# A change to a kernel

A Trainium2 kernel in Tile for eight cores. Each change is traced through the code before it is run; then its result is given, and at the end why.

## The inputs

From the reference program:

~~~python
kernel_name = 'mk_macaron_d1_jaxref_r4_9fc58e'
_drawn_inputs = setup_float32
def setup_float32(seed: int=0):
    np.random.seed(seed)
    _w = jnp.asarray
    def _L0_attn_setup():
        import math
        import jax, jax.numpy as jnp
        import numpy as np
        N_HEAD = 16
        X_INT = -100.0
        Y_INT = 1.0
        POWER = 2
        DIVISOR = 1000.0
        def polymax(x):
            m = Y_INT / X_INT
            lin_cond = (x >= X_INT) & (x <= 0)
            x_lin = jnp.where(lin_cond, x, 0.0)
            lin = jnp.where(lin_cond, m * x_lin + Y_INT, 0.0)
            pos_cond = x > 0
            x_pos = jnp.where(pos_cond, x, 0.0)
            poly = jnp.where(pos_cond, x_pos ** POWER + Y_INT, 0.0)
            return (poly + lin) / DIVISOR
        key = jax.random.key(0)
        k1, k2, k3 = jax.random.split(key, 3)
        B, T, C = (2, 512, 256)
        x = jax.random.normal(k1, (B, T, C), dtype=jnp.float32)
        W_attn = jax.random.normal(k2, (C, 3 * C), dtype=jnp.float32) * (1.0 / math.sqrt(C))
        W_proj = jax.random.normal(k3, (C, C), dtype=jnp.float32) * (1.0 / math.sqrt(C))
        return {'x': x, 'W_attn': W_attn, 'W_proj': W_proj}
    _L0_attn_in = _L0_attn_setup()
    def _L0_ffn_setup():
        import jax, jax.numpy as jnp
        import numpy as np
        key = jax.random.key(0)
        k1, k2, k3, k4, k5 = jax.random.split(key, 5)
        d_in, d_out, r = (256, 256, 32)
        x = jax.random.normal(k1, (8, 2048, d_in), dtype=jnp.float32)
        W = jax.random.normal(k2, (d_out, d_in), dtype=jnp.float32) * (1.0 / np.sqrt(d_in))
        b = jax.random.normal(k3, (d_out,), dtype=jnp.float32) * 0.01
        V_r = jax.random.normal(k4, (d_in, r), dtype=jnp.float32) * (1.0 / np.sqrt(d_in))
        C = jax.random.normal(k5, (d_out, r), dtype=jnp.float32) * (1.0 / np.sqrt(r))
        return {'x': x, 'W': W, 'b': b, 'V_r': V_r, 'C': C}
    _L0_ffn_in = _L0_ffn_setup()
    _d = {'L0_attn_x': _L0_attn_in['x'], 'L0_attn_W_attn': _L0_attn_in['W_attn'], 'L0_attn_W_proj': _L0_attn_in['W_proj'], 'L0_ffn_W': _L0_ffn_in['W'], 'L0_ffn_b': _L0_ffn_in['b'], 'L0_ffn_V_r': _L0_ffn_in['V_r'], 'L0_ffn_C': _L0_ffn_in['C']}
    _x0 = _d['L0_attn_x']
    _d['L0_attn_x'] = jax.random.normal(jax.random.fold_in(jax.random.key(0), 1), (4, 2048, 256), dtype=_x0.dtype)
    del _x0
    return _d
def setup_float32(seed=0):
    import zlib
    import numpy as np
    out = dict(_drawn_inputs(seed))
    spreads = {}
    factors = {'L0_ffn_b': 6.456}
    for name, (base, spread) in spreads.items():
        noise = np.random.default_rng([zlib.crc32(name.encode()), seed]).standard_normal(out[name].shape)
        drawn = base * np.exp(spread * noise) if base else spread * noise
        out[name] = jnp.asarray(drawn.astype(out[name].dtype))
    for name, factor in factors.items():
        out[name] = (out[name] * factor).astype(out[name].dtype)
    return out
def setup_inputs():
    return {k: jnp.asarray(v).astype(jnp.bfloat16) for k, v in setup_float32(0).items()}
~~~

## The kernel

This version passes the check below.

~~~python
import concourse.bass as bass
from concourse import mybir
BF = mybir.dt.bfloat16
F32 = mybir.dt.float32
ALU = mybir.AluOpType
AF = mybir.ActivationFunctionType
ET = mybir.EngineType
P = 128
H = 64
NCH = 8
EPS = 1e-5
GROUPS = [list(range(8))]
QS = 25.0
def input_shard_spec():
    return {"L0_attn_x": (("core_a", "core_b"), None, None)}
def kernel(tc, ins, outs):
    nc = tc.nc
    with tc.sbuf_pool(name="const", bufs=1) as cp:
        bufs = dict(
            ev=[cp.tile([P, 8, 512], BF, name=f"ev{g}") for g in range(4)],
            every=[cp.tile([P, 8, 256], BF, name=f"every{c}") for c in range(NCH)],
        )
        with tc.collective(replica_groups=GROUPS, sems=12,
                           shared_outs=[t[:] for t in bufs["ev"] + bufs["every"]]) as cc:
            body(tc, nc, ins, outs, cp, bufs, cc)
def body(tc, nc, ins, outs, cp, bufs, cc):
    x_in = ins["L0_attn_x"]
    w_attn = ins["L0_attn_W_attn"]
    w_proj = ins["L0_attn_W_proj"]
    w_ffn = ins["L0_ffn_W"]
    b_ffn = ins["L0_ffn_b"]
    v_r = ins["L0_ffn_V_r"]
    c_r = ins["L0_ffn_C"]
    out = outs[0]
    nc.scalar.preload_act_table_set("sqrt_and_others")
    w_sb = cp.tile([P, 2, 256], BF, name="w_sb")
    nc.sync.dma_start(out=w_sb[:], in_=w_ffn[:, :].rearrange("(a p) d -> p a d", p=P))
    vr_sb = cp.tile([P, 2, 32], BF, name="vr_sb")
    nc.sync.dma_start(out=vr_sb[:], in_=v_r[:, :].rearrange("(a p) r -> p a r", p=P))
    pid = nc.sync.partition_id()
    half = pid % 2
    peer = nc.s_assert_within(pid + 1 - 2 * half, 0, 7)
    xv = x_in[:, :, :].rearrange("b (c four p) d -> (b four) p c d", four=4, p=H)
    x_own = cp.tile([P, NCH, 256], BF, name="x_own")
    for g in range(4):
        s = slice(2 * g, 2 * g + 2)
        nc.sync.dma_start(out=x_own[0:H, s, :], in_=xv[bass.ds(half, 1), :, s, :].rearrange("o p c d -> (o p) c d"))
        nc.sync.dma_start(out=x_own[H:P, s, :], in_=xv[bass.ds(3 - half, 1), :, s, :].rearrange("o p c d -> (o p) c d"))
    c_sb = cp.tile([P, 2, 32], BF, name="c_sb")
    nc.scalar.dma_start(out=c_sb[:], in_=c_r[:, :].rearrange("(a p) r -> p a r", p=P))
    b_sb = cp.tile([1, 256], BF, name="b_sb")
    nc.scalar.dma_start(out=b_sb[:], in_=b_ffn[:].rearrange("(o d) -> o d", o=1))
    wkv = cp.tile([P, 2, 512], BF, name="wkv")
    nc.scalar.dma_start(out=wkv[:], in_=w_attn[:, 256:768].rearrange("(a p) d -> p a d", p=P))
    wq_raw = cp.tile([P, 2, 256], BF, name="wq_raw")
    nc.scalar.dma_start(out=wq_raw[:], in_=w_attn[:, 0:256].rearrange("(a p) d -> p a d", p=P))
    ident = cp.tile([P, P], BF, name="ident")
    ones_row = cp.tile([1, P], BF, name="ones_row")
    eps_t = cp.tile([P, 1], F32, name="eps_t")
    gtab = cp.tile([P, 2], F32, name="gtab")
    gate = cp.tile([P, 1], F32, name="gate")
    wp = cp.tile([P, 4, 256], BF, name="wp")
    wq = cp.tile([P, 2, 4, P], BF, name="wq")
    wk = cp.tile([P, 2, 4, P], BF, name="wk")
    aug = cp.tile([P, 4], F32, name="aug")
    aug1 = cp.tile([P, 1], F32, name="aug1")
    bdm = cp.tile([P, 4], F32, name="bdm")
    mlo = cp.tile([P, 1], F32, name="mlo")
    mhi = cp.tile([P, 1], F32, name="mhi")
    glo = cp.tile([P, 1], F32, name="glo")
    ghi = cp.tile([P, 1], F32, name="ghi")
    cmask = cp.tile([P, 2, 4, H], F32, name="cmask")
    nmask = cp.tile([P, 2, 4, H], F32, name="nmask")
    kT = cp.tile([P, 4, 16, P], BF, name="kT")
    qT = cp.tile([P, 4, NCH, P], BF, name="qT")
    kn = cp.tile([P, 4, 16, 32], BF, name="kn")
    vn = cp.tile([P, 16, 256], BF, name="vn")
    x1o = cp.tile([P, NCH, 256], BF, name="x1o")
    sbd = cp.tile([P, NCH, 2, 4, 4, 32], BF, name="sbd")
    U = cp.tile([P, 16, 4, 16], F32, name="U")
    weff = cp.tile([P, 2, 256], BF, name="weff")
    bh = cp.tile([1, 256], BF, name="bh")
    xT1 = [cp.tile([P, 2, 256], BF, name=f"xh2T{g}") for g in range(4)]
    XT = [cp.tile([P, 2, 2, 2, P], BF, name=f"XT{g}") for g in range(4)]
    load = {"act": 0.0, "dve": 0.0, "pool": 0.0}
    with tc.manual_schedule(engines={ET.PE, ET.Activation, ET.DVE, ET.Pool}):
        nc.gpsimd.memset(ident[:].bitcast(F32), 0.0)
        nc.gpsimd.affine_select(out=ident[:], in_=ident[:], pattern=[[-1, P]], compare_op=ALU.not_equal,
                                fill=1.0, base=0, channel_multiplier=1)
        nc.vector.memset(gtab[:, 0:1], 0.0)
        nc.vector.memset(gtab[:, 1:2], 1.0)
        nc.sync.dma_start(out=gate[:], in_=gtab[:, bass.ds(half, 1)])
        nc.vector.memset(eps_t[:], EPS)
        nc.vector.memset(ones_row[:], 1.0)
        nc.vector.memset(mlo[:], 0.0)
        nc.vector.memset(mlo[0:H, :], 1.0)
        nc.vector.memset(wp[:].bitcast(F32), 0.0)
        for hh in range(4):
            nc.sync.dma_start(
                out=wp[32 * hh : 32 * hh + 16, :, :],
                in_=w_proj[:, :].rearrange("(hg hh e) d -> hh e hg d", hg=4, hh=4)[hh],
            )
        nc.vector.memset(wq[:].bitcast(F32), 0.0)
        nc.vector.memset(wk[:].bitcast(F32), 0.0)
        nc.vector.memset(U[:, 0], 0.0)
        def consts_pool():
            nc.gpsimd.memset(aug[:], 0.0)
            nc.gpsimd.affine_select(out=aug[:], in_=aug[:], pattern=[[-32, 4]], compare_op=ALU.not_equal,
                                    fill=1.0, base=-16, channel_multiplier=1)
            nc.gpsimd.memset(bdm[:], -1.0)
            nc.gpsimd.affine_select(out=bdm[:], in_=bdm[:], pattern=[[-32, 4]], compare_op=ALU.is_ge,
                                    fill=0.0, base=0, channel_multiplier=1)
            nc.gpsimd.affine_select(out=bdm[:], in_=bdm[:], pattern=[[32, 4]], compare_op=ALU.is_ge,
                                    fill=0.0, base=31, channel_multiplier=-1)
            for a in range(2):
                nc.gpsimd.tensor_scalar(
                    out=wk[:, a].rearrange("p g (h r) -> p g h r", r=32)[:, :, :, 0:16],
                    in0=wkv[:, a, 0:256].rearrange("p (g h r) -> p g h r", g=4, h=4),
                    scalar1=1.0, scalar2=0.0, op0=ALU.mult, op1=ALU.add)
                nc.gpsimd.tensor_scalar(
                    out=wq[:, a].rearrange("p g (h r) -> p g h r", r=32)[:, :, :, 0:16],
                    in0=wq_raw[:, a].rearrange("p (g h r) -> p g h r", g=4, h=4),
                    scalar1=QS, scalar2=0.0, op0=ALU.mult, op1=ALU.add)
        def consts_pool2():
            nc.gpsimd.memset(kn[:].bitcast(F32)[:, :, :, 8:16], 0.0)
            nc.gpsimd.memset(kn[:, :, :, 16:17], 1.0)
            nc.gpsimd.memset(cmask[:], 1.0)
            nc.gpsimd.affine_select(out=cmask[0:H, 0], in_=cmask[0:H, 0], pattern=[[0, 4], [1, H]], compare_op=ALU.is_ge,
                                    fill=0.0, base=0, channel_multiplier=-1)
            nc.gpsimd.affine_select(out=cmask[:, 1], in_=cmask[:, 1], pattern=[[0, 4], [1, H]], compare_op=ALU.is_ge,
                                    fill=0.0, base=H, channel_multiplier=-1)
            nc.gpsimd.memset(sbd[:].bitcast(F32).rearrange("p c w g h r -> p (c w g h) r")[:, :, 8:16], 0.0)
        def rstd_a(pool, mv, n, tag):
            sd = pool.tile([P, n, 1], F32, name=f"sd_{tag}", tag=f"sd_{tag}")
            nc.scalar.activation(sd[:], mv[:, :, 1:2], AF.Sqrt, bias=eps_t[:])
            return sd
        def rstd_b(pool, mv, sd, n, tag):
            rs = pool.tile([P, n, 1], F32, name=f"rs_{tag}", tag=f"rs_{tag}")
            nc.vector.reciprocal(rs[:], sd[:])
            nm = pool.tile([P, n, 1], F32, name=f"nm_{tag}", tag=f"nm_{tag}")
            nc.vector.scalar_tensor_tensor(out=nm[:], in0=mv[:, :, 0:1], scalar=-1.0, in1=rs[:],
                                           op0=ALU.mult, op1=ALU.mult)
            return rs, nm
        kmap = [0, 1, 2, 3]
        def proj_steps(g, psum):
            steps = []
            def kv_step(u, w):
                b = 4 * g + 2 * u + w
                st = {}
                def pe():
                    st["p"] = ps = psum()
                    for k in range(2):
                        nc.tensor.matmul(ps[:], XT[g][:, k, u, w, :], wkv[:, k, :], start=(k == 0), stop=(k == 1))
                def ev():
                    ps = st["p"]
                    nc.scalar.copy(kn[:, 2 * u + w, :, 0:16], ps[:, 0:256].rearrange("p (h r) -> p h r", h=16))
                    if load["act"] + 0.264 < load["dve"] + 0.331:
                        nc.scalar.copy(vn[:, b, :], ps[:, 256:512])
                        load["act"] += 0.264
                    else:
                        nc.vector.tensor_copy(out=vn[:, b, :], in_=ps[:, 256:512])
                        load["dve"] += 0.331
                    load["act"] += 0.264
                return pe, ev
            def k_step(hg):
                st = {}
                def pe():
                    st["p"] = ps = psum()
                    for k in range(2):
                        nc.tensor.matmul(ps[:], wk[:, k, hg, :], XT[g][:, k].rearrange("p c w i -> p (c w i)"),
                                         start=(k == 0), stop=(k == 1))
                def ev():
                    dst = kT[:, hg, 4 * g : 4 * g + 4, :].rearrange("p b i -> p (b i)")
                    if load["act"] + 0.478 < load["dve"] + 0.598:
                        nc.scalar.copy(dst, st["p"][:])
                        load["act"] += 0.478
                    else:
                        nc.vector.tensor_copy(out=dst, in_=st["p"][:])
                        load["dve"] += 0.598
                return pe, ev
            def q_step(hp):
                st = {}
                def pe():
                    st["p"] = ps = psum()
                    for u in range(2):
                        for k in range(2):
                            nc.tensor.matmul(ps[:, 256 * u : 256 * u + 256], wq[:, k, 2 * hp + u, :], xT1[g][:, k, :],
                                             start=(k == 0), stop=(k == 1), skip_group_check=True)
                def ev():
                    qd = qT[:, 2 * hp : 2 * hp + 2, 2 * g : 2 * g + 2, :].rearrange("p u c i -> p u (c i)")
                    qs = st["p"][:].rearrange("p (u i) -> p u i", u=2)
                    if load["act"] + 0.57 < load["dve"] + 0.6:
                        nc.scalar.activation(qd, qs, AF.Identity, bias=aug1[:])
                        load["act"] += 0.57
                    else:
                        nc.vector.tensor_scalar(out=qd, in0=qs, scalar1=aug1[:], scalar2=None, op0=ALU.add)
                        load["dve"] += 0.6
                return pe, ev
            def state_step(u):
                c = 2 * g + u
                st = {}
                def pe():
                    st["p"] = ps = psum()
                    for w in range(2 if c < NCH - 1 else 1):
                        for hg in range(4):
                            for hh in range(4):
                                h = 4 * hg + hh
                                o = w * 64 + hg * 16
                                nc.tensor.matmul(ps[32 * hh : 32 * hh + 32, o : o + 16], kn[:, 2 * u + w, h, :],
                                                 vn[:, 2 * c + w, 16 * h : 16 * h + 16], start=True, stop=True,
                                                 skip_group_check=True)
                def ev():
                    sp = st["p"][:, 0:128].rearrange("p (w g r) -> p w g r", w=2, g=4)
                    for w in range(2 if c < NCH - 1 else 1):
                        b = 2 * c + w
                        nc.vector.tensor_tensor(out=U[:, b + 1], in0=sp[:, w], in1=U[:, b], op=ALU.add)
                    nc.gpsimd.tensor_tensor(
                        sbd[:, c].rearrange("p w g h r -> p (w g) h r")[:, :, :, 0:16],
                        U[:, 2 * c : 2 * c + 2].rearrange("p w g r -> p (w g) r").unsqueeze(2).to_broadcast([P, 8, 4, 16]),
                        bdm[:].unsqueeze(1).unsqueeze(3).to_broadcast([P, 8, 4, 16]), ALU.mult)
                    load["dve"] += 0.27
                    load["pool"] += 1.0
                return pe, ev
            for u in range(2):
                for w in range(2):
                    steps.append(kv_step(u, w))
            steps += [k_step(hg) for hg in range(4)]
            steps += [q_step(0), q_step(1), state_step(0), state_step(1)]
            return steps
        with tc.sbuf_pool(name="small", bufs=2) as small:
            with tc.sbuf_pool(name="p1", bufs=4) as wp1, tc.psum_pool(name="ps1", bufs=2) as ps1:
                T = [dict() for _ in range(NCH)]
                mv1 = {}
                sd1 = {}
                rn1 = {}
                def weights():
                    nc.scalar.mul(bh[:], b_sb[:], 0.5)
                    rt = ps1.tile([P, 512], BF, name="rt", tag="T")
                    vrT = cp.tile([32, 512], BF, name="vrT")
                    for a in range(2):
                        nc.tensor.transpose(rt[0:32, a * P : a * P + P], vr_sb[:, a, :], ident[:])
                        nc.tensor.transpose(rt[0:32, 256 + a * P : 256 + a * P + P], c_sb[:, a, :], ident[:])
                    nc.scalar.copy(vrT[:], rt[0:32, :])
                    for k in range(2):
                        wps = ps1.tile([P, 256], F32, name="wps", tag="X", bufs=3)
                        for ob in range(2):
                            nc.tensor.matmul(wps[:, ob * P : ob * P + P], w_sb[:, ob, k * P : k * P + P], ident[:],
                                             start=(ob == 0), stop=False, skip_group_check=True)
                        nc.tensor.matmul(wps[:], vrT[:, k * P : k * P + P], vrT[:, 256:512], start=False, stop=True,
                                         skip_group_check=True)
                        nc.scalar.mul(weff[:, k, :], wps[:], 0.5)
                def bn1(t):
                    g = t // 2
                    if t % 2 == 0:
                        mv1[g] = wp1.tile([P, 2, 2], F32, name="mv1")
                    st = wp1.tile([P, 6], F32, name="st")
                    nc.vector.bn_stats(st[:], x_own[:, t, :])
                    nc.vector.bn_aggr(mv1[g][:, t % 2, :], st[:])
                    if t % 2 == 1:
                        sd1[g] = rstd_a(wp1, mv1[g], 2, "a")
                def xh(t):
                    g = t // 2
                    if t % 2 == 0:
                        rn1[g] = rstd_b(wp1, mv1[g], sd1[g], 2, "a")
                    rs, nm = rn1[g]
                    T[t]["xh"] = x = wp1.tile([P, 256], BF, name="xh")
                    nc.gpsimd.tensor_scalar(out=x[:], in0=x_own[:, t, :], scalar1=rs[:, t % 2], scalar2=nm[:, t % 2],
                                            op0=ALU.mult, op1=ALU.add)
                def peA(t):
                    T[t]["X"] = X = ps1.tile([P, 256], F32, name="X", tag="X", bufs=3)
                    nc.tensor.matmul(X[:], ident[:], x_own[:, t, :], start=True, stop=False, skip_group_check=True)
                    nc.tensor.matmul(X[:], ones_row[:], bh[:], start=False, stop=False, skip_group_check=True)
                    Tt = ps1.tile([P, 2, P], BF, name="Tt", tag="T")
                    for k in range(2):
                        nc.tensor.transpose(Tt[:, k, :], T[t]["xh"][:, k * P : k * P + P], ident[:])
                    T[t]["xT"] = xT = wp1.tile([P, 2, P], BF, name="xT")
                    nc.scalar.copy(xT[:], Tt[:])
                def peB(t):
                    X, xT = T[t]["X"], T[t]["xT"]
                    for k in range(2):
                        nc.tensor.matmul(X[:], xT[:, k, :], weff[:, k, :], start=False, stop=(k == 1), skip_group_check=True)
                    nc.scalar.copy(x1o[:, t, :], X[:])
                def bn2(t):
                    st = wp1.tile([P, 6], F32, name="st2")
                    nc.vector.bn_stats(st[:], x1o[:, t, :])
                    T[t]["mv"] = mv = wp1.tile([P, 1, 2], F32, name="mv2")
                    nc.vector.bn_aggr(mv[:, 0, :], st[:])
                    T[t]["sd"] = rstd_a(wp1, mv, 1, "b")
                def xh2(t):
                    rs, nm = rstd_b(wp1, T[t]["mv"], T[t]["sd"], 1, "b")
                    T[t]["xh2"] = x = wp1.tile([P, 256], BF, name="xh2")
                    nc.vector.tensor_scalar(out=x[:], in0=x1o[:, t, :], scalar1=rs[:, 0], scalar2=nm[:, 0],
                                            op0=ALU.mult, op1=ALU.add)
                def peC(t):
                    g = t // 2
                    Tt = ps1.tile([P, 2, P], BF, name="T2", tag="T")
                    for k in range(2):
                        nc.tensor.transpose(Tt[:, k, :], T[t]["xh2"][:, k * P : k * P + P], ident[:])
                    nc.scalar.copy(xT1[g][:, :, (t % 2) * P : (t % 2) * P + P], Tt[:])
                    if t % 2 == 1:
                        send(g)
                def place(g, src, who):
                    for w in range(2):
                        o = H * (w ^ who)
                        nc.sync.dma_start(
                            out=XT[g][:, :, :, w, o : o + H].rearrange("p k c i -> p (k c) i"),
                            in_=src.rearrange("p (kc w i) -> p kc w i", kc=4, w=2)[:, :, w, :])
                def send(g):
                    ev = bufs["ev"][g]
                    inc = cc.remote_dma_broadcast_einops(ev[:], xT1[g][:].rearrange("p k i -> p (k i)"),
                                                         remote_sem=cc.sems[g], repeat="R p f -> S p R f")
                    cc.wait_inc(cc.sems[g], inc, acquire=[ev[:]])
                    place(g, xT1[g][:].rearrange("p k i -> p (k i)"), 0)
                    place(g, ev[:, bass.ds(peer, 1), :].rearrange("p o f -> p (o f)"), 1)
                def ps_proj():
                    return ps1.tile([P, 512], F32, name="pq", tag="Q", bufs=3)
                weights()
                stages = [(0, bn1), (3, xh), (4, peA), (5, peB), (6, bn2), (7, xh2), (8, peC)]
                projq = []
                for k in range(NCH + 9):
                    if k == 1:
                        consts_pool()
                    if k == 3:
                        nc.vector.tensor_reduce(out=aug1[:], in_=aug[:], axis=mybir.AxisListType.X, op=ALU.max)
                        nc.vector.scalar_tensor_tensor(out=bdm[:], in0=aug[:], scalar=1.0001e4, in1=bdm[:],
                                                       op0=ALU.mult, op1=ALU.add)
                        nc.vector.tensor_scalar(out=bdm[:], in0=bdm[:], scalar1=1e4, scalar2=None, op0=ALU.min)
                        nc.vector.tensor_scalar(out=mhi[:], in0=mlo[:], scalar1=-1.0, scalar2=1.0, op0=ALU.mult, op1=ALU.add)
                        nc.vector.scalar_tensor_tensor(out=glo[:], in0=mhi[:], scalar=gate[:], in1=mlo[:],
                                                       op0=ALU.mult, op1=ALU.add)
                        nc.vector.tensor_tensor(out=ghi[:], in0=mlo[:], in1=gate[:], op=ALU.mult)
                        nc.vector.tensor_scalar(out=ghi[:], in0=ghi[:], scalar1=-1.0, scalar2=1.0, op0=ALU.mult, op1=ALU.add)
                    if k == 9:
                        consts_pool2()
                        nc.vector.tensor_scalar(out=cmask[:, 0], in0=cmask[:, 0], scalar1=glo[:], scalar2=None, op0=ALU.mult)
                        nc.vector.tensor_scalar(out=cmask[:, 1], in0=cmask[:, 1], scalar1=ghi[:], scalar2=None, op0=ALU.mult)
                        nc.vector.tensor_scalar(out=nmask[:], in0=cmask[:], scalar1=-1.0, scalar2=None, op0=ALU.mult)
                    for lag, fn in reversed(stages):
                        if 0 <= k - lag < NCH:
                            fn(k - lag)
                for g in range(2):
                    steps = proj_steps(g, ps_proj)
                    prev = None
                    for pe, ev in steps:
                        pe()
                        if prev:
                            prev()
                        prev = ev
                    prev()
            load.update(act=0.0, dve=0.0, pool=0.0)
            with tc.sbuf_pool(name="at", bufs=8) as at, tc.sbuf_pool(name="ep", bufs=2) as ep, \
                    tc.psum_pool(name="psA", bufs=3) as psA, \
                    tc.psum_pool(name="psY", bufs=1) as psY, tc.psum_pool(name="psG", bufs=1) as psG:
                slots = []
                for c in range(NCH):
                    mk = lambda kind, b, t: dict(c=c, kind=kind, b=b, t=t)
                    seq = []
                    F = list(range(4 * c // 2))
                    if not F:
                        seq += [[mk("dd", 0, 0), mk("a", 0, 1)], [mk("a", 0, 0), mk("dd", 0, 1)]]
                    else:
                        seq += [[mk("full", F[0], 0), mk("full", F[0], 1)],
                                [mk("dd", 2 * c, 0), mk("full", F[1], 1)],
                                [mk("a", 2 * c, 0), mk("a", 2 * c, 1)],
                                [mk("full", F[1], 0), mk("dd", 2 * c, 1)]]
                        seq += [[mk("full", b, 0), mk("full", b, 1)] for b in F[2:]]
                    for i, s in enumerate(seq):
                        slots.append(dict(c=c, items=s, first=(i == 0), last=(i == len(seq) - 1)))
                ys = {}
                chains = []
                front = []
                proj = []
                for g in (2, 3):
                    proj += proj_steps(g, lambda: psG.tile([P, 512], F32, name="pg", tag="g"))
                def score_ops(I):
                    c, b, t, kind, sc = I["c"], I["b"], I["t"], I["kind"], I["sc"]
                    ops = []
                    for hg in range(4):
                        for u in range(2):
                            ps = slice(32 * (2 * t + u), 32 * (2 * t + u) + 32)
                            if kind == "full":
                                ops.append((sc[:, u, hg * P : hg * P + P], kT[ps, hg, b, :], qT[ps, hg, c, :]))
                            elif kind == "a":
                                ops.append((sc[:, u, hg * H : hg * H + H], kT[ps, hg, b, :], qT[ps, hg, c, H:P]))
                    if kind == "dd":
                        for hg in range(4):
                            for w in range(2):
                                for u in range(2):
                                    ps = slice(32 * (2 * t + u), 32 * (2 * t + u) + 32)
                                    o = w * 256 + hg * H
                                    ops.append((sc[:, u, o : o + H], kT[ps, hg, b + w, :], qT[ps, hg, c, w * H : w * H + H]))
                    return ops
                def merge(l0, l1, k):
                    res = []
                    i = j = 0
                    while i < len(l0) or j < len(l1):
                        res += l0[i : i + k] + l1[j : j + k]
                        i += k
                        j += k
                    return res
                def do_scores(n):
                    for I in slots[n]["items"]:
                        I["r"] = at.tile([P, 2, 512], BF, name="r")
                        if I["kind"] == "dd":
                            I["lm"] = at.tile([P, 2, 512], BF, name="lm", tag="lm", bufs=2)
                        I["sc"] = psA.tile([P, 2, 512], F32, name="sc")
                    for o, l, r in merge(*[score_ops(I) for I in slots[n]["items"]], 2):
                        nc.tensor.matmul(o, l, r, start=True, stop=True, skip_group_check=True)
                def relu(dst, src, n):
                    a, d = 0.051 + n * 0.000833, 0.065 + n * 0.00104
                    if load["act"] + a <= load["dve"] + d:
                        load["act"] += a
                        nc.scalar.activation(dst, src, AF.Relu)
                    else:
                        load["dve"] += d
                        nc.vector.tensor_scalar(out=dst, in0=src, scalar1=0.0, scalar2=None, op0=ALU.max)
                mb = cmask[:].rearrange("p w g i -> p (w g i)").unsqueeze(1).to_broadcast([P, 2, 512])
                nb = nmask[:].rearrange("p w g i -> p (w g i)").unsqueeze(1).to_broadcast([P, 2, 512])
                def do_evac(n):
                    items = slots[n]["items"]
                    for I in items:
                        if I["kind"] == "dd":
                            load["dve"] += 2.27
                    for I in items:
                        kind, r, sc = I["kind"], I["r"], I["sc"]
                        if kind == "full":
                            relu(r[:], sc[:], 1024)
                        elif kind == "a":
                            relu(r[:, :, 0:256], sc[:, :, 0:256], 512)
                        else:
                            nc.vector.scalar_tensor_tensor(out=r[:], in0=sc[:], scalar=0.0, in1=mb, op0=ALU.max, op1=ALU.mult)
                            nc.vector.scalar_tensor_tensor(out=I["lm"][:], in0=sc[:], scalar=-1e4, in1=nb,
                                                           op0=ALU.add, op1=ALU.mult)
                def do_square(n):
                    for I in slots[n]["items"]:
                        r = I["r"]
                        I["r2"] = r2 = at.tile([P, 2, 512], BF, name="r2")
                        w = 256 if I["kind"] == "a" else 512
                        f = w / 512
                        np_ = 0
                        if load["pool"] + 1.107 * f <= load["dve"] + 0.6 * f:
                            load["pool"] += 1.107 * f
                            np_ = 1
                            nc.gpsimd.tensor_tensor(r2[:, 0, 0:w], r[:, 0, 0:w], r[:, 0, 0:w], ALU.mult)
                        load["dve"] += 0.07 + 0.267 * f * (2 - np_)
                        nc.vector.tensor_tensor(r2[:, np_:2, 0:w], r[:, np_:2, 0:w], r[:, np_:2, 0:w], ALU.mult)
                def av_ops(I):
                    b, t, kind, r, r2 = I["b"], I["t"], I["kind"], I["r"], I["r2"]
                    passes = [r, r2] if kind != "dd" else [r, I["lm"], r2]
                    units = {"full": [(b, 0, 0, P)], "a": [(b, 0, H, P)], "dd": [(b, 0, 0, H), (b + 1, 256, H, P)]}[kind]
                    ops = []
                    for rr in passes:
                        for vb, c0, y0, y1 in units:
                            n = y1 - y0
                            for hg in range(4):
                                for u in range(2):
                                    hh = 2 * t + u
                                    h = 4 * hg + hh
                                    ops.append((hh, hg, y0, y1, vn[:, vb, 16 * h : 16 * h + 16],
                                                rr[:, u, c0 + hg * n : c0 + hg * n + n]))
                    return ops
                def do_av(n):
                    S = slots[n]
                    c = S["c"]
                    if S["first"]:
                        y = psY.tile([P, 4, P], F32, name="y")
                        ys[c] = y
                        for w in range(2):
                            for hg in range(4):
                                nc.tensor.matmul(y[:, hg, w * H : w * H + H],
                                                 sbd[:, c, w, hg].rearrange("p h r -> p (h r)"),
                                                 qT[:, hg, c, w * H : w * H + H],
                                                 start=(hg == 0 and w == 0), stop=False, skip_group_check=True)
                    y = ys[c]
                    for hh, hg, y0, y1, l, r in merge(*[av_ops(I) for I in S["items"]], 2):
                        nc.tensor.matmul(y[32 * hh : 32 * hh + 16, hg, y0:y1], l, r, start=False, stop=False,
                                         skip_group_check=True)
                    if S["last"]:
                        yT = ep.tile([P, 4, P], BF, name="yT")
                        nc.scalar.mul(yT[:], y[:], 1e-7)
                        load["act"] += 0.48
                        chains.append([n + 4, phase3(c, yT)])
                def phase3(c, yT):
                    st = {}
                    def x_pe():
                        X = psG.tile([P, 512], F32, name="X3", tag="g")
                        st["X"] = X
                        nc.tensor.matmul(X[:, 0:256], ident[:], x1o[:, c, :], start=True, stop=False, skip_group_check=True)
                        for hg in range(4):
                            nc.tensor.matmul(X[:, 0:256], yT[:, hg, :], wp[:, hg, :], start=False, stop=(hg == 3),
                                             skip_group_check=True)
                    def x_ev():
                        st["x2"] = x2 = ep.tile([P, 256], F32, name="x2")
                        nc.scalar.copy(x2[:], st["X"][:, 0:256])
                        st3 = ep.tile([P, 6], F32, name="st3")
                        nc.vector.bn_stats(st3[:], st["X"][:, 0:256])
                        st["mv"] = mv3 = ep.tile([P, 1, 2], F32, name="mv3")
                        nc.vector.bn_aggr(mv3[:, 0, :], st3[:])
                        load["act"] += 0.27
                        load["dve"] += 0.45
                    def sq():
                        st["sd"] = rstd_a(ep, st["mv"], 1, "c")
                        load["act"] += 0.19
                    def xh3():
                        rs3, nm3 = rstd_b(ep, st["mv"], st["sd"], 1, "c")
                        st["xh"] = x = ep.tile([P, 256], BF, name="xh3")
                        nc.vector.tensor_scalar(out=x[:], in0=st["x2"][:], scalar1=rs3[:, 0], scalar2=nm3[:, 0],
                                                op0=ALU.mult, op1=ALU.add)
                        load["dve"] += 0.5
                    def t_pe():
                        st["T"] = Tt = psG.tile([P, 2, P], BF, name="T3", tag="g")
                        for k in range(2):
                            nc.tensor.transpose(Tt[:, k, :], st["xh"][:, k * P : k * P + P], ident[:])
                    def t_ev():
                        st["xT"] = xT = ep.tile([P, 2, P], BF, name="xT3")
                        nc.scalar.copy(xT[:], st["T"][:])
                        load["act"] += 0.27
                    def f_pe():
                        st["F"] = F = psG.tile([P, 512], F32, name="F3", tag="g")
                        nc.tensor.matmul(F[:, 0:256], ones_row[:], bh[:], start=True, stop=False, skip_group_check=True)
                        for k in range(2):
                            nc.tensor.matmul(F[:, 0:256], st["xT"][:, k, :], weff[:, k, :], start=False, stop=(k == 1),
                                             skip_group_check=True)
                    def f_ev():
                        st["o"] = o_t = ep.tile([P, 256], BF, name="o_t", bufs=4)
                        nc.vector.tensor_tensor(out=o_t[:], in0=st["F"][:, 0:256], in1=st["x2"][:], op=ALU.add)
                        load["dve"] += 0.33
                    def send():
                        every = bufs["every"][c]
                        sem = cc.sems[4 + c]
                        inc = cc.remote_dma_broadcast_einops(every[:], st["o"][:], remote_sem=sem, repeat="R p f -> S p R f")
                        cc.wait_inc(sem, inc, acquire=[every[:]])
                        ov = out[:, :, :].rearrange("b (c four p) d -> c four p b d", four=4, p=H)
                        ev = every[:].rearrange("p (b two) d -> p b two d", two=2)
                        for w in range(2):
                            for two in range(2):
                                q = two if w == 0 else 3 - two
                                nc.sync.dma_start(out=ov[c, q], in_=ev[H * w : H * w + H, :, two, :])
                    return [("pe", x_pe, x_ev, 2), ("ew", sq, None, 1), ("ew", xh3, None, 2), ("pe", t_pe, t_ev, 3),
                            ("pe", f_pe, f_ev, 2), ("ew", send, None, 0)]
                def slot(n):
                    for fn in front:
                        fn()
                    front.clear()
                    pes = []
                    for ch in chains:
                        if ch[0] > n and n < N + 2:
                            continue
                        kind, fn, ev, gap = ch[1][0]
                        if kind == "pe":
                            if pes:
                                continue
                            pes.append(fn)
                            front.append(ev)
                        else:
                            fn()
                        ch[1].pop(0)
                        ch[0] = n + gap
                    chains[:] = [ch for ch in chains if ch[1]]
                    if not pes and proj:
                        pe, ev = proj.pop(0)
                        pes.append(pe)
                        front.append(ev)
                    if n < N:
                        do_scores(n)
                        do_evac(n)
                    for fn in pes:
                        fn()
                    if 1 <= n <= N:
                        do_square(n - 1)
                    if 2 <= n <= N + 1:
                        do_av(n - 2)
                N = len(slots)
                n = 0
                while n < N + 2 or chains or front:
                    slot(n)
                    n += 1
~~~

## The check

Each version is built for the chip and then run in the instruction-level simulator with its race detector on. The run must end, and the outputs must be finite and agree with the reference within bounds. A version can fail by a data race, a semaphore race, a deadlock, NaN or inf, wrong values, a read of memory that it has not written, or a refusal by the build. The simulator fills memory that was never written with NaN and refuses most reads of bytes that still belong to an earlier tile. Tile gives a tile its slot at its first write; tiles of one tag take their slots in the order in which the code first writes them, while other ready work may be reordered; a deadlock over slots is found when the kernel is built. The race detector takes semaphore waits and drains, with what follows from them, as order. Queue order serves between TensorE's matmuls and transposes, except in the row-tile case below; on another engine it does not order a compute instruction's write after an earlier compute instruction's read, whatever the distance. It also counts as data races, when nothing orders them, two engines on one PSUM bank and 32-partition quadrant, reads included; two matmuls from different row tiles of one tiling mode into one bank and quadrant; and two Pool instructions in which different Q7 cores both read or both write the same 16 partitions, the cores being counted from each operand's start partition. A wait on an engine's compute instruction covers its earlier compute instructions. Most reads of SBUF or PSUM bytes last written under another tensor's name are refused, padding included.

## Change 1, to the kernel above

~~~diff
--- before.py
+++ after.py
@@ -32,11 +32,10 @@
     v_r = ins["L0_ffn_V_r"]
     c_r = ins["L0_ffn_C"]
     out = outs[0]
-    nc.scalar.preload_act_table_set("sqrt_and_others")
     w_sb = cp.tile([P, 2, 256], BF, name="w_sb")
-    nc.sync.dma_start(out=w_sb[:], in_=w_ffn[:, :].rearrange("(a p) d -> p a d", p=P))
+    nc.scalar.dma_start(out=w_sb[:], in_=w_ffn[:, :].rearrange("(a p) d -> p a d", p=P))
     vr_sb = cp.tile([P, 2, 32], BF, name="vr_sb")
-    nc.sync.dma_start(out=vr_sb[:], in_=v_r[:, :].rearrange("(a p) r -> p a r", p=P))
+    nc.scalar.dma_start(out=vr_sb[:], in_=v_r[:, :].rearrange("(a p) r -> p a r", p=P))
     pid = nc.sync.partition_id()
     half = pid % 2
     peer = nc.s_assert_within(pid + 1 - 2 * half, 0, 7)
@@ -54,6 +53,7 @@
     nc.scalar.dma_start(out=wkv[:], in_=w_attn[:, 256:768].rearrange("(a p) d -> p a d", p=P))
     wq_raw = cp.tile([P, 2, 256], BF, name="wq_raw")
     nc.scalar.dma_start(out=wq_raw[:], in_=w_attn[:, 0:256].rearrange("(a p) d -> p a d", p=P))
+    nc.scalar.preload_act_table_set("sqrt_and_others")
     ident = cp.tile([P, P], BF, name="ident")
     ones_row = cp.tile([1, P], BF, name="ones_row")
     eps_t = cp.tile([P, 1], F32, name="eps_t")
@@ -153,14 +153,15 @@
                         nc.tensor.matmul(ps[:], XT[g][:, k, u, w, :], wkv[:, k, :], start=(k == 0), stop=(k == 1))
                 def ev():
                     ps = st["p"]
-                    nc.scalar.copy(kn[:, 2 * u + w, :, 0:16], ps[:, 0:256].rearrange("p (h r) -> p h r", h=16))
-                    if load["act"] + 0.264 < load["dve"] + 0.331:
+                    kd, ks = kn[:, 2 * u + w, :, 0:16], ps[:, 0:256].rearrange("p (h r) -> p h r", h=16)
+                    if load["act"] + 0.53 < load["dve"] + 0.66:
+                        nc.scalar.copy(kd, ks)
                         nc.scalar.copy(vn[:, b, :], ps[:, 256:512])
-                        load["act"] += 0.264
+                        load["act"] += 0.53
                     else:
+                        nc.vector.tensor_copy(out=kd, in_=ks)
                         nc.vector.tensor_copy(out=vn[:, b, :], in_=ps[:, 256:512])
-                        load["dve"] += 0.331
-                    load["act"] += 0.264
+                        load["dve"] += 0.66
                 return pe, ev
             def k_step(hg):
                 st = {}
@@ -315,8 +316,7 @@
                 def ps_proj():
                     return ps1.tile([P, 512], F32, name="pq", tag="Q", bufs=3)
                 weights()
-                stages = [(0, bn1), (3, xh), (4, peA), (5, peB), (6, bn2), (7, xh2), (8, peC)]
-                projq = []
+                stages = [(4, peA), (8, peC), (5, peB), (7, xh2), (6, bn2), (0, bn1), (3, xh)]
                 for k in range(NCH + 9):
                     if k == 1:
                         consts_pool()
@@ -325,20 +325,20 @@
                         nc.vector.scalar_tensor_tensor(out=bdm[:], in0=aug[:], scalar=1.0001e4, in1=bdm[:],
                                                        op0=ALU.mult, op1=ALU.add)
                         nc.vector.tensor_scalar(out=bdm[:], in0=bdm[:], scalar1=1e4, scalar2=None, op0=ALU.min)
+                    if k == 9:
+                        consts_pool2()
                         nc.vector.tensor_scalar(out=mhi[:], in0=mlo[:], scalar1=-1.0, scalar2=1.0, op0=ALU.mult, op1=ALU.add)
                         nc.vector.scalar_tensor_tensor(out=glo[:], in0=mhi[:], scalar=gate[:], in1=mlo[:],
                                                        op0=ALU.mult, op1=ALU.add)
                         nc.vector.tensor_tensor(out=ghi[:], in0=mlo[:], in1=gate[:], op=ALU.mult)
                         nc.vector.tensor_scalar(out=ghi[:], in0=ghi[:], scalar1=-1.0, scalar2=1.0, op0=ALU.mult, op1=ALU.add)
-                    if k == 9:
-                        consts_pool2()
                         nc.vector.tensor_scalar(out=cmask[:, 0], in0=cmask[:, 0], scalar1=glo[:], scalar2=None, op0=ALU.mult)
                         nc.vector.tensor_scalar(out=cmask[:, 1], in0=cmask[:, 1], scalar1=ghi[:], scalar2=None, op0=ALU.mult)
                         nc.vector.tensor_scalar(out=nmask[:], in0=cmask[:], scalar1=-1.0, scalar2=None, op0=ALU.mult)
-                    for lag, fn in reversed(stages):
+                    for lag, fn in stages:
                         if 0 <= k - lag < NCH:
                             fn(k - lag)
-                for g in range(2):
+                for g in range(1):
                     steps = proj_steps(g, ps_proj)
                     prev = None
                     for pe, ev in steps:
@@ -370,7 +370,7 @@
                 chains = []
                 front = []
                 proj = []
-                for g in (2, 3):
+                for g in (1, 2, 3):
                     proj += proj_steps(g, lambda: psG.tile([P, 512], F32, name="pg", tag="g"))
                 def score_ops(I):
                     c, b, t, kind, sc = I["c"], I["b"], I["t"], I["kind"], I["sc"]
@@ -400,7 +400,7 @@
                     return res
                 def do_scores(n):
                     for I in slots[n]["items"]:
-                        I["r"] = at.tile([P, 2, 512], BF, name="r")
+                        I["r"] = at.tile([P, 2, 512], BF, name="r", bufs=10)
                         if I["kind"] == "dd":
                             I["lm"] = at.tile([P, 2, 512], BF, name="lm", tag="lm", bufs=2)
                         I["sc"] = psA.tile([P, 2, 512], F32, name="sc")
@@ -544,7 +544,7 @@
                     front.clear()
                     pes = []
                     for ch in chains:
-                        if ch[0] > n and n < N + 2:
+                        if ch[0] > n and n < N + LAG:
                             continue
                         kind, fn, ev, gap = ch[1][0]
                         if kind == "pe":
@@ -568,10 +568,16 @@
                         fn()
                     if 1 <= n <= N:
                         do_square(n - 1)
-                    if 2 <= n <= N + 1:
-                        do_av(n - 2)
+                    if LAG <= n <= N + LAG - 1:
+                        do_av(n - LAG)
+                    if n < 7 and len(pes) == 1 and front and proj:
+                        front.pop(0)()
+                        pe, ev = proj.pop(0)
+                        pe()
+                        front.append(ev)
                 N = len(slots)
+                LAG = 3
                 n = 0
-                while n < N + 2 or chains or front:
+                while n < N + LAG or chains or front:
                     slot(n)
                     n += 1
~~~

### Trace

1. Hunks in order.
 - Loads of `w_sb` and `vr_sb` move from sync to scalar. The activation table preload moves behind the scalar loads.
 - `kv_step.ev` puts both evacuations of one PSUM tile on one engine. Buffers: `kn`, `vn`, tags Q and g.
 - `stages` is reordered and run forwards; `projq` goes.
 - The `mhi/glo/ghi` arithmetic moves from k=3 to k=9.
 - Projection group 1 moves from `ps_proj` (tag Q, 3 slots) to `psG` (tag g, 1 slot), ahead of groups 2 and 3.
 - `r` gets 10 slots, up from 8.
 - The lag of `do_av` goes from 2 to 3 through `LAG`.
 - For n < 7 a second projection step may run per slot.

2. DMA move. SP and ACT may both start plain DMAs into SBUF. `weights()` reads `w_sb`, `vr_sb` and `c_sb` through tiles, so Tile's waits follow the loads. Closed.

3. `kv_step.ev`. `kd` is [P,16,16] bf16 in SBUF and `ks` is an fp32 PSUM read of the same shape. The Trainium skill's PSUM page lets VectorE and ScalarE read PSUM; `tensor_copy` is legal here. One engine now reads the bank, which removes a possible pairing rather than adding one.

4. Stage order at step k: peA(k-4), peC(k-8), peB(k-5), xh2(k-7), bn2(k-6), bn1(k), xh(k-3). Is each input traced before its reader?
 - peA(0) at k=4 reads `xh` made at k=3.
 - peB(0) at k=5 reads `X` and `xT` made at k=4.
 - bn2(0) at k=6 reads `x1o` from k=5; xh2(0) at k=7 reads `sd` from k=6; peC(0) at k=8 reads `xh2` from k=7.
 - xh(0) at k=3 needs `sd1[0]` from bn1(1) at k=1.
 
 Each producer is a step or more older. Tag X now holds X(t+1) and X(t) together, two of three slots. `xh`, `xT` and `st` have four. The last trip, k=16, does peC(8-1=7). Closed.

5. Masks at k=9: `mhi`, `glo` and `ghi` are written just before `cmask` is scaled by `glo` and `ghi`. `consts_pool2()` writes `cmask` first. `aug1` and `bdm` stay at k=3, after `consts_pool()` at k=1. Closed.

6. Space. Two more `r` slots add 2 × 2048 B per partition. No build total is printed, and the growth is small. PSUM: `psA` 3×2 banks, `psY` 1, `psG` 1, total 8, unchanged.

7. Does LAG = 3 lock `lm`, which has 2 slots? The first dd items fall in slots 0, 1, 3, 5, 7, 9. The third `lm` is first written in do_evac(3), and needs the first one's readers, do_av(0), traced later in outer slot 3. DVE waits on PE there. PE reaches do_av(0) through do_scores(3), whose `sc` slots were freed by evac(1) and evac(2), and through a projection matmul whose `psG` slot was freed by the front evacuation. None of these follows evac(3) on DVE, so no cycle shows. Slot 5 needs do_av(1), in outer slot 4: free. `r` reuses slot n-5 and `r2` the same; both were read at n-2.

8. `y` has one slot. do_av of the next chunk's first slot comes in the outer slot after the last one's `nc.scalar.mul(yT[:], y[:], 1e-7)`. Fine. The tail: `n < N + LAG` covers do_av(71) at n=74, then chains are forced on. Fine.

9. Are projections ready in time? Chunk c takes 2c+2 slots (2, 4, 6, 8, …), starting at 0, 2, 6, 12, 20, 30, 42, 56; N=72. `proj` now has 36 steps: group 1 is 0–11, group 2 is 12–23. Within a group: kv 4, k 4, q 2, state 2. So group 2 has kv 12–15, k 16–19, q 20–21.

10. First trips. In slots 0–4 each slot runs one step through `pes`, then the new lines `front.pop(0)()` and `pe()` run another: steps 0–9. The q steps 8 and 9 run in slot 4; ev9 runs at the start of slot 5. Chunk 2 begins at slot 6, so its `qT` is ready. In slot 5 chain 0 is due (`chains.append([n + 4, ...])` with n=1): x_pe takes `pes`, x_ev is popped, step 10 runs. Slot 6: chain 0 waits until 7, so steps 11 and 12 run. Thirteen steps are done.

11. From slot 7 one step runs, only under `if not pes and proj`. By hand:
 - 7: chain 0 sq; step 13. 8: xh3; step 14.
 - 9: chain 1 x_pe (last slot 5, due 9); none.
 - 10: chain 0 t_pe; none.
 - 11: chain 1 sq; step 15. 12: xh3; step 16.
 - 13: chain 0 f_pe; none. 14: chain 1 t_pe; none.
 - 15: chain 2 x_pe (last slot 11, due 15); none. Chain 0 sends.
 - 16: step 17.
 - 17: chain 1 f_pe; none. 18: step 18. 19: step 19.
 - 20: chain 2 t_pe; none.

12. Slot 20 opens chunk 4. Its items are `mk("full", F[0], 0)` and `mk("full", F[0], 1)`; do_scores(20) reads `qT[ps, hg, c, :]` with c=4. The only writer is group 2's q_step, `qT[:, 2 * hp : 2 * hp + 2, 2 * g : 2 * g + 2, :]` with g=2. Those are steps 20 and 21, run in slots 21 and 22, evacuated in 22 and 23. Could slot 20's front hold them? It holds ev19, a k_step. So the matmuls of slot 20 are traced before any write of chunk 4 of `qT`, and slots 21 and 22 read it likewise in part or whole.

13. Would a dependency rescue it? Tile orders by traced accesses: the read is traced first, so the later write is held behind the read. PE is in manual order too. The removed supply is the cause: group 2 used to start at slot 0 with only groups 2 and 3 queued. `qT` is one const tile with no memset, so those columns were never written.

14. Remaining: group 1's state evacuations reach `sbd[:, 2]` at slot 6, read by do_av(6) in outer slot 9. Fine.

15. Weighing: steps 2–8 and 10 close. Step 12 is certain on every schedule: matmuls read 128 `qT` columns per head group that nothing has written. NaN in the scores would only be its consequence. Forecast: a read of memory never written, at slot 20.

Verdict before the run: it reads memory that it has not written, or goes out of bounds (chance of passing: 4 in 100).

### Result

The version read memory that it had not written, or went out of bounds.

~~~text
concourse.bass_interp.WorkerFailure: Worker process crashed during simulation: 1 (exit code 1), 2 (exit code 1), 3 (exit code 1), 4 (exit code 1), 5 (exit code 1), 6 (exit code 1), 7 (exit code 1), 8 (exit code 1)
Worker 1 raised RuntimeError: Attempt to read data for sbuf tensor qT_177 (id: 43) accessed memory that's uninitialized
(The other workers' errors are in this exception's `raised`, and on stderr.)
~~~

## Trying a fix

Step 12 names this fault: worker 1's "uninitialized" read of `qT_177` fits chunk 4's `qT` at slot 20. Steps 20 and 21 must be traced by slot 19. Widening the doubled projection window supplies this, and `psG` keeps its single slot with group 1 still deferred.

~~~diff
--- before.py
+++ after.py
@@ -571,5 +571,5 @@
                     if LAG <= n <= N + LAG - 1:
                         do_av(n - LAG)
-                    if n < 7 and len(pes) == 1 and front and proj:
+                    if n < 10 and len(pes) == 1 and front and proj:
                         front.pop(0)()
                         pe, ev = proj.pop(0)
~~~

Slots 7, 8 and 9 add one projection step each, so step 21 runs in slot 18 and is evacuated in slot 19, one slot early. State step 22 runs in slot 19, before do_av(20). Group 3's q steps end by slot 36, before slot 42. Slot 9 evacuates `x_ev` early, as slot 5 does. Buffers are unchanged; a race hidden behind the crash remains the main risk. Chance of passing: 88 in 100.

The patched version passed the check.

The result confirms that the longer window supplies chunk 4's queries in time, and shows no race behind the crash; the patched version was not run on a chip. It cures the fault. Given up is the one-step pace in slots 7 to 9: they take two PE stages, and slot 9 runs `x_ev` early. Another place is the choice of `pes`, where a projection near its deadline could go before a chain.

## Why change 1 failed

A queued producer must be evacuated, in program order, before the first instruction that reads its output; here an evacuation in the `front` of the reading slot would still be in time, since `front` runs before `do_scores`. That follows from program order: a read traced first cannot wait for a later write. Before the change only groups 2 and 3 were queued, with group 2 at the head and its q steps numbered 8 and 9, far ahead of chunk 4.

A chip would be harmed too (not run): the code has chunk 4's scores multiply leftover bytes, because its queries do not exist yet.

The trace in hindsight. The forecast was right. Step 12 decided it, resting on the counts of steps 9 to 11, which recount correctly: ten steps by slot 4, thirteen by slot 6, step 19 in slot 19. Step 4 is false in its last trip, "k=16, does peC(8-1=7)": `k - lag` is then 8, which fails `< NCH`, so peC(7) runs at k=15 and k=16 runs no stage. Nothing depends on it. The result bears out the answer of step 13 that no dependency rescues the read. The failing version also settles the lock question of step 7: a deadlock over slots is found when the kernel is built, and this version was built and reached the simulation. The patched version keeps the queue of three groups and the lag of 3 and passes, so neither is a fault in itself once the projections keep pace.

To carry over. When producer steps are moved into a queue that shares its slots with other work, simulate the queue slot by slot and compare each producer's evacuation with the first slot that reads it, for every later group and not only the one moved.
